# A change to a kernel

A Trainium2 kernel in raw Bass. Each change is traced through the code before it is run; then its result is given, and at the end why.

## The inputs

The reference program's inputs, by name, type and shape:

~~~text
L0_attn_x: float32 [2, 1024, 512]
L0_attn_Wq: float32 [512, 512]
L0_attn_bq: float32 [512]
L0_attn_Wk: float32 [512, 16]
L0_attn_bk: float32 [16]
L0_attn_Wv: float32 [512, 16]
L0_attn_bv: float32 [16]
L0_attn_Wo: float32 [512, 512]
L0_attn_bo: float32 [512]
L0_ffn_w_gate_up: float32 [2752, 512]
L0_ffn_w_down: float32 [512, 1376]
L1_attn_Wq: float32 [512, 512]
L1_attn_Wk: float32 [512, 128]
L1_attn_Wv: float32 [512, 128]
L1_attn_Wo: float32 [512, 512]
L1_ffn_W_base: float32 [512, 512]
L1_ffn_b_base: float32 [512]
L1_ffn_W_router: float32 [8, 512]
L1_ffn_lora_A: float32 [8, 16, 512]
L1_ffn_lora_B: float32 [8, 512, 16]
~~~

## The kernel

This version passes the check below. Parts that the changes do not touch are left out, as marked.

~~~python
from contextlib import ExitStack
import concourse.bass as bass
from concourse import mybir
ALU = mybir.AluOpType
ACT = mybir.ActivationFunctionType
BF16 = mybir.dt.bfloat16
F32 = mybir.dt.float32
F32R = mybir.dt.float32r
U32 = mybir.dt.uint32
AX_X = mybir.AxisListType.X
P = 128
B, N, D = 2, 1024, 512
T = B * N
TT = T // P
KC = D // P
CH = 512
NCH = T // CH
# ... lines 18 to 22 left out
TPC = CH // P
# ... lines 24 to 38 left out
HI_LAG = 2
# ... lines 40 to 44 left out
HALF = P // 2
XN_RING = [4, TT]
NX = TPC * HG
MAX_END = [1.0, 0.95]
LAST_MAX_END = [0.42, 0.0]
AHEAD = [6, NX]
FIRST_PROJ = [7, 2]
STEPS_PER_QUAD = 3
# ... lines 53 to 62 stand in the diff
    kts = TPC * (qc + 1) if causal else KT
    heads = (0, 2, 1, 3) if n == GROUPS - 1 and not causal else range(HG)
    return [(kt, h, max(0, kt - TPC * qc) * P if causal else 0) for kt in range(kts) for h in heads]
def weight_views(t, j):
    w = width_f(j)
    gu = KC * 2 * P
    return (t[:, 0:gu].rearrange("p (q c) -> p q c", c=P)[:, :, 0:w], t[0:w, gu:gu + D])
def row0(h):
# ... lines 71 to 81 left out
        before = [(n - 1, 1, None, None)] if n else []
# ... lines 83 to 86 left out
            for i, norm in enumerate(NORMS):
                first = first + r[0][2 + step * i:2 + step * (i + 1)] + [norm]
            first = first + r[0][2 + step * len(NORMS):]
        blocks.append(first[:2] + before + first[2:] + r[1][:2] + [(n, 0, None, None)] + r[1][2:])
    blocks[-1].append((B * NG - 1, 1, None, None))
    return blocks
def maxima_in_product(i, k, count):
    j = 4 * (i - FIRST_MAX_AT) + k - 1
# ... lines 95 to 102 stand in the diff
    w = max_width(causal, c, qt)
    return P if w == P else 2 * P if w == 2 * P else CH if w <= CH else 2 * CH
def masked_by_vector(causal, c):
    return causal and c > 0
def norms_through(causal):
    items = [item for block in max_blocks(causal) for item in block]
    return items.index(NORMS[-1]) + 1
def tail_ring():
# ... lines 111 to 113 left out
def build(nc, x, wq0, bq0, wk0, bk0, wv0, bv0, wo0, bo0, wgu, wdn, wq1, wk1, wv1, wo1,
          wbase, bbase, wrt, la, lb, rcos, rsin, out):
    ctx = ExitStack()
    with ctx:
        def sb(name, shape, dt=F32):
            return ctx.enter_context(nc.sbuf_tensor(name, shape, dt))
        def sem(name):
            return ctx.enter_context(nc.semaphore(name))
# ... lines 122 to 124 left out
        acc = sb("acc", [P, TT, D])
        xnT = sb("xnT", [P, KC, T])
# ... lines 127 to 139 left out
        stats = sb("stats", [P, TT, 6])
# ... lines 141 to 145 left out
        with ExitStack() as own:
# ... lines 147 to 154 left out
            x_hi = fb("x_hi", [P, 2, KC, CH], F32R)
            x_lo = fb("x_lo", [P, 2, KC, CH], F32R)
# ... lines 157 to 159 left out
        NQ = KC + 1
# ... lines 161 to 212 left out
        q32 = [region(CH) for _ in range(NQ)]
# ... lines 214 to 242 left out
        assert used[0] <= AR - 2 * KC * D
        ps = ctx.enter_context(nc.psum_tensor("ps", [P, 8 * CH], F32))
        def bank(i, n=1):
            return ps[:, i * CH:(i + n) * CH]
        def sems(l):
            names = (
                     "eps_done sqrt_done xn_ready xn_T xnT_ready acc_biased q_ready q32_ready rope_done hi_done rest_ready mid_done "
                     "lo_done p_masked v_ready v_done v_slot_ready s_ready p_ready pv_done o_copied x_ready "
# ... lines 251 to 257 stand in the diff
            S["q_out"] = [sem(f"q_out{m}_{l}") for m in range(NQ)]
            S["slot_in"] = [sem(f"slot_in{u}_{l}") for u in range(SLOTS)]
            S["m_in"] = [sem(f"m_in{c}_{l}") for c in range(QC)]
            S["o_out"] = [sem(f"o_out{c}_{l}") for c in range(QC)]
            S["raw_in"] = [sem(f"raw_in{i}_{l}") for i in range(2 - 2 * l)]
            S["stored"] = [sem(f"stored{i}_{l}") for i in range(8 * l)]
            S["wo_in"] = sem(f"wo_in_{l}")
            S["wf_in"] = sem(f"wf_in_{l}")
            S["wr_in"] = sem(f"wr_in_{l}")
            S["wp_in"] = sem(f"wp_in_{l}")
            return S
        L = [sems(0), sems(1)]
        x_in = [sem(f"x_in{g}") for g in range(NCH)]
        rope_in = sem("rope_in")
        bias_in = [sem("bias_in0"), sem("bias_in1")]
        swap = [i ^ 1 for i in range(32)]
        const_a = sem("const_a")
        const_b = sem("const_b")
        iota_done = sem("iota_done")
        sel_made = sem("sel_made")
        dve_chain = sem("dve_chain")
        KVW = [DH, NG * DH]
        V_STEPS = [NCH, TT]
        per_group = [sum(len(main_items(l == 1, c)) for c in range(QC)) for l in (0, 1)]
        group_quads = [n // HG for n in per_group]
# ... lines 283 to 288 stand in the diff
            def load_output_weight(l):
                sp.dma_start(w_o[:, :, :], (wo0, wo1)[l].rearrange("(k p) n -> p k n", p=P)).then_inc(L[l]["wo_in"], 16)
            def load_projections(l):
                S = L[l]
                wq, wk, wv = ((wq0, wk0, wv0), (wq1, wk1, wv1))[l]
                kw = KVW[l]
                r = "(k p) n -> p k n"
                sp.dma_start(w_q[:, :, :], wq.rearrange(r, p=P)).then_inc(S["wp_in"], 16)
# ... lines 297 to 304 left out
            def load_ffn0(js):
                S = L[0]
                for j in js:
# ... lines 308 to 310 left out
                    if j >= 2:
                        sp.wait_ge(S["w_ready"], j - 1)
                    for g in range(2):
                        sp.dma_start(gu[:, :, g, 0:w], wgu[:, g * F + j * P:g * F + j * P + w].rearrange("(k p) n -> p k n", p=P)).then_inc(S["raw_in"][j % 2], 16)
                    sp.dma_start(raw[0:w, GU:GU + D], wdn[j * P:j * P + w, :]).then_inc(S["raw_in"][j % 2], 16)
            def load_ffn1():
                S = L[1]
                r = "(k p) n -> p k n"
                sp.dma_start(w_ar[:, :, 0:E * R], la.rearrange(r, p=P)).then_inc(S["wr_in"], 16)
                sp.dma_start(w_ar[:, :, E * R:E * R + E], wrt.rearrange(r, p=P)).then_inc(S["wr_in"], 16)
                sp.dma_start(w_base, wbase.rearrange(r, p=P)).then_inc(S["wf_in"], 16)
# ... lines 322 to 328 stand in the diff
                    p = part1[m][:, s, :] if l else part0[m][:, s, :].bitcast(F32)
                    rows = slice(s * DH, (s + 1) * DH)
                    cols = slice(cc * CH, (cc + 1) * CH)
                    if m < KC:
                        h0 = b * H + m * (P // DH)
                        dst, src = qparts[l][h0:h0 + P // DH, rows, cols], p
                    elif l == 0:
                        dst, src = kparts[l][b:b + 1, rows, cols], p[0:DH, :]
# ... lines 337 to 380 left out
            def store_o(l, n, c):
# ... lines 382 to 384 left out
                for h in range(HG):
                    head = n % NG * HG + h
                    r = head % (P // DH) * DH
                    sp.dma_start(xnT[r:r + DH, head // (P // DH), b * N + c * CH:b * N + (c + 1) * CH],
# ... lines 389 to 391 left out
            def attention(l):
# ... lines 393 to 411 left out
                for n in range(GROUPS):
# ... lines 413 to 420 left out
                    store_o(l, n, 1)
                    if l == 0 and n == 2:
                        sp.wait_ge(S["q_ready"], NCH * NQ)
                        load_projections(1)
                    if l == 0 and n == GROUPS - 4:
                        sp.wait_ge(S["wo_ready"], 1)
                        load_output_weight(1)
# ... lines 428 to 434 stand in the diff
            load_projections(0)
            load_ffn0(range(W_SLOTS + 2, FT))
            for l in (0, 1):
                S = L[l]
                if l == 1:
                    sp.wait_ge(L[0]["y2_ready"], TT)
                    load_ffn1()
# ... lines 442 to 451 left out
        def _(pool):
# ... lines 453 to 471 left out
            for l in (0, 1):
                S = L[l]
                pool.wait_ge(S["lo_done"], NQ)
# ... lines 475 to 487 left out
                def low(c):
                    pool.wait_ge(S["xo_hi_done"], KC * (c + 1))
                    pool.tensor_tensor(xo_lo[:, c % 2, :, :], xnT[:, :, c * CH:(c + 1) * CH], xo_hi[:, c % 2, :, :].bitcast(F32),
                                       ALU.subtract).then_inc(S["xo_ready"], 1)
                at = 0
                for n in range(GROUPS):
                    for c in range(QC):
                        if c == 1 and 1 <= n <= TT // 2:
# ... lines 496 to 498 left out
                            for t in (2 * n - 2, 2 * n - 1):
                                pool.tensor_tensor(acc[:, t, :], acc[:, t, :], bias_o[:, :], ALU.add).then_inc(S["acc_biased"], 1)
                        if (n, c) == (GROUPS - 5, 0):
                            pool.wait_ge(S["wo_hi_done"], KC)
                            pool.tensor_tensor(wo_lo[:, :, :], w_o[:, :, :], wo_hi[:, :, :].bitcast(F32), ALU.subtract).then_inc(S["wo_ready"], 1)
# ... lines 504 to 522 left out
        def _(act):
            for l in (0, 1):
# ... lines 525 to 528 left out
                def copy_T(g):
                    for t in range(g * TPC, (g + 1) * TPC):
                        act.wait_ge(S["xn_T"], t + 1)
                        src = bank(T_BANKS[t % 4] if l else 4 + t % 4)
                        act.activation(xnT[:, :, t * P:(t + 1) * P], src.rearrange("p (k q) -> p k q", k=KC), ACT.Copy).then_inc(S["xnT_ready"], 1)
                def copy_hl(g):
                    for t in range(g * TPC, (g + 1) * TPC):
                        act.wait_ge(S["hl_ready"], t + 1)
                        act.activation(hl[:, t, :], bank(3 + t % 4)[:, 0:E * R + E], ACT.Copy).then_inc(S["hl_sb"], 1)
# ... lines 538 to 541 left out
                    copy_T(1)
                    copy_T(2)
                    deviation(1, 3)
                    copy_hl(0)
                    copy_T(3)
                    for g in range(1, NCH):
                        copy_hl(g)
                if l == 0:
# ... lines 550 to 555 stand in the diff
                        if r and n < W_SLOTS - 1:
                            act.wait_ge(S["slot_free"], (W_SLOTS - 1) * NCH * (r - 1) + (W_SLOTS - 1) * (NCH - 1) + n + 1)
                        elif r:
                            act.wait_ge(S["y_ready"], TT * r)
                        for raw, hi in zip(weight_views(w_raw[:, j % 2, :], j), weight_views(w_hi[:, n, :], j)):
                            act.activation(hi, raw, ACT.Copy).then_inc(S["whi_done"], 1)
                    def gate(r, c, n):
                        j = ROUNDS[r][n]
                        w = width_f(j)
                        act.wait_ge(S["gu_ready"], NCH * W_SLOTS * r + c * len(ROUNDS[r]) + n + 1)
                        act.activation(sil[0:w, n % 2, :], bank(n % 2)[0:w, :], ACT.Silu).then_inc(S["silu_done"], 1)
# ... lines 567 to 573 stand in the diff
                    for r, js in enumerate(ROUNDS):
                        for c in range(NCH):
                            after = c == NCH - 1 and r < len(ROUNDS) - 1
                            gate(r, c, 0)
                            if r == 0 and c < NCH - 1:
                                copy_T(c + 1)
                            x_high(c + 1)
                            gate(r, c, 1)
# ... lines 582 to 585 left out
                            if len(js) > 2:
                                gate(r, c, 2)
                            if after:
                                for j in ROUNDS[r + 1][1:]:
                                    w_high(j)
                else:
                    act.wait_ge(S["gap_done"], 1)
                    act.activation(egap, gap, ACT.Exp).then_inc(S["egap_done"], 1)
# ... lines 594 to 600 stand in the diff
                    dst = part1[m][0:rows, 0, :] if l else part0[m][0:rows, 0, :]
# ... lines 602 to 614 stand in the diff
                    src = bank(i % 3)
                    if l == 0:
                        rows = 2 * DH if m == KC else P
                        bias = bias_q[:, m:m + 1] if m < KC else bias_kv[:, 0:1]
                        high(i, src, bias if m < KC else bias_kv[0:DH, 0:1])
                        act.activation(q32[m][0:rows, :], src[0:rows, :], ACT.Identity, bias=bias).then_inc(S["q32_ready"], 1)
                    else:
                        act.activation(q32[m], src, ACT.Copy).then_inc(S["q32_ready"], 1)
                def split(i):
                    if HI_LAG <= i < NCH * NQ + HI_LAG:
                        high_roped(i - HI_LAG)
                    if i > HI_LAG:
                        middle(i - HI_LAG - 1)
                def copy_hwT(t):
                    act.wait_ge(S["hwT_ready"], t + 1)
                    act.activation(hwT[:, t % HWT_RING, :], bank(7)[:, 0:P], ACT.Copy).then_inc(S["hwT_sb"], 1)
                def copy_v(t):
                    b, kt = divmod(t, KT)
                    act.wait_ge(S["v_ready"], t + 1)
                    src = bank(7)[:, 0:KVW[1]].rearrange("p (h d) -> p h d", h=NG)
                    act.activation(v_all[:, b * NG:(b + 1) * NG, kt, 0:DH], src, ACT.Copy).then_inc(S["v_done"], 1)
                if l == 0:
                    for i in range(NCH * NQ):
                        whole(i)
                else:
                    for i in range(NQ):
                        whole(i)
                    copy_hwT(0)
                    copied = NQ
                    for t in range(TT):
# ... lines 645 to 660 stand in the diff
                act.sem_inc(S["p_ready"], SP_RING)
                def xo_high(c, k):
                    if c < QC:
                        act.wait_ge(S["x_done"], norms_through(l == 1))
                    else:
                        act.wait_ge(S["on_ready"], (c - QC) * KC + k + 1)
                        act.wait_ge(S["y2_ready"], (c - 1) * TPC)
                    act.activation(xo_hi[:, c % 2, k, :], xnT[:, k, c * CH:(c + 1) * CH], ACT.Copy).then_inc(S["xo_hi_done"], 1)
                def attend():
                    local = 0
                    halves = 0
                    def copy_o(n, c, through):
                        act.wait_ge(S["pv_done"], through + PQ)
                        act.wait_ge(S["o_out"][c], (n + 1) * O_BYTES)
                        act.activation(o_sb[c], bank(7), ACT.Copy).then_inc(S["o_copied"], 1)
                    before = None
                    for n in range(GROUPS):
                        for c in range(QC):
                            for i, (kt, h, q0) in enumerate(main_items(l == 1, c, n)):
# ... lines 680 to 685 stand in the diff
                                if i == COPY_AT and before:
                                    copy_o(*before)
                                if n == GROUPS - 6 and c == 0 and h == 0:
                                    if kt == 0:
                                        act.wait_ge(S["wo_in"], 16)
                                    if kt < KC:
                                        act.activation(wo_hi[:, kt, :], w_o[:, kt, :], ACT.Copy).then_inc(S["wo_hi_done"], 1)
                                if n == GROUPS - 2 and h == 0 and halves < 2 * KC:
                                    xo_high(*divmod(halves, KC))
                                    halves += 1
                            before = (n, c, local // HG)
# ... lines 697 to 700 left out
                        xo_high(c, k)
                    if l == 0 and c == QC:
                        deviation(1, 0)
        @block.vector
        def _(dve):
            made = [0]
            def chained(ins):
                ins.then_inc(dve_chain, 1)
# ... lines 709 to 720 stand in the diff
                wait_chain()
                dve.tensor_scalar(var[:, q], mv[:, q, 1], EPS, None, ALU.add).then_inc(S["eps_done"], 1)
            def normalise(l, g):
                S = L[l]
                ts = range(g * TPC, (g + 1) * TPC)
                q = slice(g * TPC, (g + 1) * TPC)
                dve.wait_ge(S["sqrt_done"], g + 1)
                chained(dve.reciprocal(rstd[:, q], std[:, q]))
                wait_chain()
                chained(dve.tensor_tensor(nwt[:, q], rstd[:, q], rstd[:, q], ALU.mult))
                wait_chain()
                chained(dve.tensor_tensor(std[:, q], nwt[:, q], var[:, q], ALU.mult))
                wait_chain()
                chained(dve.tensor_scalar(nwt[:, q], std[:, q], -0.5, 1.5, ALU.mult, ALU.add))
                wait_chain()
                chained(dve.tensor_tensor(std[:, q], rstd[:, q], nwt[:, q], ALU.mult))
                wait_chain()
                for t in ts:
                    if t >= XN_RING[l]:
                        dve.wait_ge(S["xn_T"], t - XN_RING[l] + 1)
                    dve.tensor_scalar(xn[l][t % XN_RING[l]], acc[:, t, :], mv[:, t, 0:1], std[:, t:t + 1], ALU.subtract,
                                      ALU.mult).then_inc(S["xn_ready"], 1)
            for l in (0, 1):
                S = L[l]
                if l == 0:
                    def x_low(i):
                        c = i % NCH
# ... lines 748 to 753 stand in the diff
                        last = None
                        for raw, hi, lo in zip(weight_views(w_raw[:, j % 2, :], j), weight_views(w_hi[:, n, :], j),
                                               weight_views(w_lo[:, n, :], j)):
                            last = dve.tensor_tensor(lo, raw, hi.bitcast(F32), ALU.subtract)
                        last.then_inc(S["w_ready"], 1)
                    def hidden(r, c, n):
                        w = width_f(ROUNDS[r][n])
                        i = NCH * W_SLOTS * r + c * len(ROUNDS[r]) + n + 1
                        dve.wait_ge(S["silu_done"], i)
                        dve.tensor_tensor(hid[0:w, n % 2, :], sil[0:w, n % 2, :], bank(2 + n % 2)[0:w, :], ALU.mult).then_inc(S["prod_done"], 1)
                        dve.wait_ge(S["prod_done"], i)
                        dve.tensor_copy(h_hi[0:w, n % 2, :], hid[0:w, n % 2, :]).then_inc(S["hhi_done"], 1)
                        dve.wait_ge(S["hhi_done"], i)
                        dve.tensor_tensor(h_lo[0:w, n % 2, :], hid[0:w, n % 2, :], h_hi[0:w, n % 2, :].bitcast(F32),
                                          ALU.subtract).then_inc(S["hid_done"], 1)
# ... lines 769 to 780 stand in the diff
                    for r, js in enumerate(ROUNDS):
                        for c in range(NCH):
                            after = c == NCH - 1 and r < len(ROUNDS) - 1
                            hidden(r, c, 0)
                            hidden(r, c, 1)
                            if r == 0 and c < 2:
                                first_moments(c + 2)
                            if r < len(ROUNDS) - 1 or c < NCH - 1:
                                x_low(NCH * r + c + 1)
# ... lines 790 to 795 left out
                            for t in range(c * TPC, (c + 1) * TPC):
                                dve.wait_ge(S["y_ready"], TT * r + t + 1)
                                dve.tensor_tensor(acc[:, t, :], acc[:, t, :], bank(4 + t % TPC), ALU.add).then_inc(S["y_evac"], 1)
# ... lines 799 to 803 left out
                else:
# ... lines 805 to 811 left out
                    dve.tensor_tensor(gap, top[:, :, 1], top[:, :, 0], ALU.subtract).then_inc(S["gap_done"], 1)
# ... lines 813 to 842 left out
                        dve.tensor_tensor(hw[:, t, :].rearrange("p (e r) -> p e r", e=E),
                                          hl[:, t, 0:E * R].rearrange("p (e r) -> p e r", e=E), g, ALU.mult).then_inc(S["hw_done"], 1)
                if l:
                    dve.wait_ge(rope_in, 32)
                def take_v(c):
                    dve.wait_ge(S["v_ready"], c + 1)
                    src = bank(7)[:, 0:2 * DH * TPC].rearrange("p (t d) -> p t d", t=TPC)
# ... lines 850 to 856 stand in the diff
                    wait_chain()
                    chained(dve.tensor_tensor(q32[m], q32[m], rope_cos[:, pos], ALU.mult))
                    chained(dve.tensor_tensor(rest[m], rest[m], rope_sin[:, pos], ALU.mult))
# ... lines 860 to 877 stand in the diff
                    src = bank(3 + 2 * (j % 2), 2)
                    dve.wait_ge(S["x_ready"], j + 1)
                    if n is None:
                        o = xnT[:, h:h + 2, c * CH:(c + 1) * CH]
                        dve.tensor_tensor(o, o, src.rearrange("p (k q) -> p k q", k=2), ALU.mult).then_inc(S["x_done"], 1)
                        return
                    if qt is not None:
# ... lines 885 to 892 left out
                    dve.scalar_tensor_tensor(low, src[0:NX, 0:P], -1.0, hi if l else hi.bitcast(F32), ALU.mult,
                                             ALU.subtract).then_inc(S["m_ready"], 1)
# ... lines 895 to 911 left out
                def base_evac(t):
                    dve.wait_ge(S["b_ready"], t + 1)
                    dve.tensor_tensor(acc[:, t, :], acc[:, t, :], bank(3 + t % 4), ALU.add).then_inc(S["b_evac"], 1)
                def roped(i):
                    if i < NCH * NQ:
                        rope(i)
                    if HI_LAG <= i < NCH * NQ + HI_LAG:
                        remainder(i - HI_LAG)
                    if i > HI_LAG:
                        lowest(i - HI_LAG - 1)
                first = max_blocks(l == 1)[0]
                count = min(first.index((0, 0, None, None)) + AHEAD[l] - 1, len(first))
                if l:
                    for t in range(TT):
                        for r in ROPES[t][:-1]:
                            roped(r)
                        base_evac(t)
                        roped(ROPES[t][-1])
# ... lines 930 to 937 stand in the diff
                            for j in maxima_in_product(i, k, count):
# ... lines 939 to 948 stand in the diff
                        dve.wait_ge(S["o_out"][c % QC], (groups + 1) * O_BYTES)
                    dve.reciprocal(inv[:, c0:c1, :], inv[:, c0:c1, :]).then_inc(S["inv_ready"], 1)
                for n, block_ in enumerate(max_blocks(l == 1)):
                    if n == GROUPS - 4:
                        invert(0, QC, NG)
                    for item in block_[done if n == 0 else 0:]:
                        maximum(done, *item)
                        done += 1
                ring = tail_ring()
                def norm(c):
                    for k in range(KC):
                        r = ring.index(("norm", c, k))
                        dve.wait_ge(S["norm_ready"], c - QC + 1)
                        o = xnT[:, k, c * CH:(c + 1) * CH]
                        dve.tensor_tensor(o, o, bank(3 + r % 4), ALU.mult).then_inc(S["on_ready"], 1)
                def low(c):
                    dve.wait_ge(S["xo_hi_done"], KC * (c + 1))
                    dve.tensor_tensor(xo_lo[:, c % 2, :, :], xnT[:, :, c * CH:(c + 1) * CH], xo_hi[:, c % 2, :, :].bitcast(F32),
                                      ALU.subtract).then_inc(S["xo_ready"], 1)
                def evac(t0, t1):
                    for t in range(t0, t1):
# ... lines 970 to 972 left out
                        if l == 0:
                            dve.tensor_tensor(acc[:, t, :], acc[:, t, :], src, ALU.add).then_inc(S["y2_evac"], 1)
                        else:
                            if t >= 8:
                                dve.wait_ge(S["stored"][t % 8], 16)
                            dve.tensor_tensor(res[t % 8], acc[:, t, :], src, ALU.add).then_inc(S["y2_evac"], 1)
# ... lines 979 to 1008 left out
        def _(pe):
# ... lines 1010 to 1014 left out
            for l in (0, 1):
                S = L[l]
                def transpose_x(t):
                    pe.wait_ge(S["xn_ready"], t + 1)
                    if t >= 4:
                        pe.wait_ge(S["xnT_ready"], t - 3)
# ... lines 1021 to 1024 left out
                if l == 0:
                    for t in range(TPC):
                        transpose_x(t)
                    pe.sem_inc(S["hid_done"], 1)
                    pe.sem_inc(S["y_evac"], 1)
                    def chunk_of_round(r, js, c):
                        p = c % 2
                        base = NCH * W_SLOTS * r + c * len(js)
                        def down(n):
                            w = width_f(js[n])
                            pe.wait_ge(S["hid_done"], base + n + 2)
                            if n == 0:
                                pe.wait_ge(S["y_evac"], TT * r + c * TPC + 1)
                                pe.wait_ge(S["xnT_ready"], min(TT, (c + 2) * TPC))
                            for t in range(TPC):
                                q = slice(t * P, (t + 1) * P)
                                last = passes(bank(4 + t), h_hi[0:w, n % 2, q], h_lo[0:w, n % 2, q], w_hi[0:w, n, GU:GU + D],
                                              w_lo[0:w, n, GU:GU + D], n == 0, n == len(js) - 1)
                                if n == len(js) - 1:
# ... lines 1044 to 1056 stand in the diff
                            last.then_inc(S["gu_ready"], 1)
                            if n == 0 and r == 0 and c < NCH - 1:
                                pe.wait_ge(S["y_evac"], c * TPC + 1)
                                for t in range((c + 1) * TPC, (c + 2) * TPC):
                                    transpose_x(t)
                            if n >= 1:
                                down(n - 1)
                        down(len(js) - 1)
# ... lines 1065 to 1067 left out
                else:
                    def lora_in(g):
                        for t in range(g * TPC, (g + 1) * TPC):
                            pe.wait_ge(S["xnT_ready"], t + 1)
# ... lines 1072 to 1075 left out
                            for k in range(KC):
                                last = pe.matmul(bank(3 + t % 4)[:, 0:E * R + E], xnT[:, k, t * P:(t + 1) * P], w_ar[:, k, :],
# ... lines 1078 to 1088 left out
                    def base_product(t):
                        if t >= 4:
                            pe.wait_ge(S["b_evac"], t - 3)
                        for k in range(KC):
                            pe.matmul(bank(3 + t % 4), xnT[:, k, t * P:(t + 1) * P], w_base[:, k, :], start=(k == 0), stop=False)
# ... lines 1094 to 1119 left out
                def tail_step(step):
                    unit, k = divmod(step, KC)
# ... lines 1122 to 1147 left out
                starts = [sum(len(b) for b in blocks[:n]) for n in range(GROUPS)]
# ... lines 1149 to 1197 left out
                        at.append(before + (0 if causal else cost * k0 // w))
                        before += cost if closes else 0
                    return [OFFSET[l] + a * MAX_END[l] * group_items / max(1, before) for a in at]
                def first_piece(piece):
                    j, n = piece[:2]
                    if n is not None and j == starts[n] and piece[-2]:
                        pe.wait_ge(S["slot_in"][n % SLOTS], (n // SLOTS + 1) * (16 * 12))
                if l == 0:
# ... lines 1206 to 1212 stand in the diff
                        pe.wait_ge(S["y_evac"], TT * len(ROUNDS) + 1)
                    for t in range(TPC):
                        last = pe.transpose(bank(7)[:, 2 * DH * t:2 * DH * (t + 1)], q32[KC][0:2 * DH, t * P:(t + 1) * P],
                                            ident[0:2 * DH, 0:2 * DH])
                    last.then_inc(S["v_ready"], 1)
                def value_product(t):
                    pe.wait_ge(*((S["v_done"], t) if t else (S["hwT_sb"], TT)))
                    for k in range(KC):
                        last = pe.matmul(bank(7)[:, 0:kw], xnT[:, k, t * P:(t + 1) * P], w_kv[:, k, kw:2 * kw],
# ... lines 1222 to 1228 stand in the diff
                        wide = P if m < KC or l else 2 * kw
                        w = w_q[:, k, m * P:(m + 1) * P] if m < KC else w_kv[:, k, 0:wide]
                        last = pe.matmul(bank(i % 3)[0:wide, :], w, xnT[:, k, c * CH:(c + 1) * CH],
                                         start=(k == 0), stop=(k == KC - 1))
                    if k1 == KC:
                        last.then_inc(S["q_ready"], 1)
                first = pieces(0, 0, cut(0))
                count = min(cut(0), len(blocks[0]))
# ... lines 1237 to 1239 left out
                        todo.sort(key=lambda piece: piece[5])
                    for piece in todo:
                        if piece[0] == 0 and piece[-2]:
                            pe.wait_ge(S["slot_in"][0], 16 * 12)
                            pe.wait_ge(*((S["b_evac"], TT) if l else (S["y_evac"], TT * len(ROUNDS) + 1)))
                        max_piece(*piece)
                if l == 0:
                    for i in range(NCH * NQ):
# ... lines 1248 to 1256 stand in the diff
                        product(i)
                        base_product(i)
                    for i in range(3, NQ):
                        product(i)
                    transpose_hw(0)
                    for t in range(TT):
                        if t < TT - 1:
                            transpose_hw(t + 1)
# ... lines 1265 to 1277 stand in the diff
                    pending = []
                    local = 0
                    masked = 0
                    def pv_quad():
                        quad = [pending.pop(0) for _ in range(HG)]
                        pe.wait_ge(S["p_ready"], quad[-1][0] + 1 + SP_RING)
                        if quad[-1][1]:
                            pe.wait_ge(S["p_masked"], quad[-1][1])
# ... lines 1286 to 1291 left out
                    for n in range(GROUPS):
# ... lines 1293 to 1300 left out
                            steps = [a * LAST_MAX_END[l] for a in pace(todo)]
                            tail_at = 0
                        done = 0
                        i_g = 0
                        for c in range(QC):
                            items = main_items(causal, c, n)
                            nkt = len(items) // HG
                            for i, (kt, h, q0) in enumerate(items):
# ... lines 1309 to 1314 stand in the diff
                                    mm = pe.matmul(bank(slot)[:, q0:CH], k_slot1[u][0:ROWS[1] + MROWS, kt * P:(kt + 1) * P],
                                                   q_slot1[u][0:ROWS[1] + MROWS, c, h, q0:CH], start=True, stop=True)
                                else:
                                    r = row0(h)
                                    mm = pe.matmul(bank(slot)[:, q0:CH], k_slot[u][r:r + ROWS[0] + MROWS, kt * P:(kt + 1) * P].bitcast(F32R),
                                                   q_slot[u][r:r + ROWS[0] + MROWS, c, h % 2, q0:CH].bitcast(F32R), start=True, stop=True,
                                                   tile_position=(r, 0))
                                mm.then_inc(S["s_ready"], 1)
                                pending.append((local, masked, n, c, kt, h, q0, nkt))
                                local += 1
                                i_g += 1
                                while done < len(todo) and (steps[done] < i_g or i_g == group_items):
# ... lines 1327 to 1336 left out
                    while pending:
# ... lines 1338 to 1375 left out
~~~

## The check

Each version is built for the chip and then run in the instruction-level simulator with its race detector on. The run must end, and the outputs must be finite and agree with the reference within bounds. A version can fail by a data race, a semaphore race, a deadlock, NaN or inf, wrong values, a read of memory that it has not written, or a refusal by the build. The simulator fills memory that was never written with NaN and refuses most reads of bytes that still belong to an earlier tile. The race detector takes semaphore waits and drains, with what follows from them, as order. Queue order serves between TensorE's matmuls and transposes, except in the row-tile case below; on another engine it does not order a compute instruction's write after an earlier compute instruction's read, whatever the distance. It also counts as data races, when nothing orders them, two engines on one PSUM bank and 32-partition quadrant, reads included; two matmuls from different row tiles of one tiling mode into one bank and quadrant; and two Pool instructions in which different Q7 cores both read or both write the same 16 partitions, the cores being counted from each operand's start partition. A wait on an engine's compute instruction covers its earlier compute instructions. Most reads of SBUF or PSUM bytes last written under another tensor's name are refused, padding included.

## Change 1, to the kernel above

~~~diff
--- before.py
+++ after.py
@@ -53,10 +53,14 @@
 O_BYTES = 128
 T_BANKS = (0, 1, 2, 7)
 HWT_RING = 8
-ROPES = [[0, 1], [2], [3, 4], [5], [6, 7], [8], [9, 10], [11], [12], [13], [14], [15], [16], [17], [18], [19]]
+ROPES = [[0, 1], [2, 3], [4], [5, 6], [7], [8, 9], [10, 11], [12, 13], [14], [15, 16], [17], [18], [19], [20], [21], [22]]
+PRODUCTS = [[5], [6, 7], [8], [9, 10], [11], [12, 13], [14], [15, 16], [17], [18, 19], [], [], [], [], [], []]
 FIRST_MAX_AT = 13
 ROWS_AT = [17, 20]
 LOAD_AT = [13, 17]
+def block_of(i):
+    c, r = divmod(i, KC + 1)
+    return c, (r + KC) % (KC + 1)
 def width_f(j):
     return min(P, F - j * P)
 def main_items(causal, qc, n=0):
@@ -95,8 +99,8 @@
     return range(j, min(j + 2, count)) if i >= FIRST_MAX_AT and k % 2 else range(0)
 def maxima_behind_value(t, count):
     return range(t * count // TT, (t + 1) * count // TT)
-def product_behind(t):
-    return range(KC + 1 + t, KC + 2 + t) if KC + 1 + t < NCH * (KC + 1) else range(0)
+def products_through(t):
+    return KC + 1 + sum(len(p) for p in PRODUCTS[:t + 1])
 def max_width(causal, qc, qt):
     return (TPC * qc + qt + 1) * P if causal else N
 def segment(causal, c, qt):
@@ -251,7 +255,7 @@
                      "x_done mhi_done m_ready inv_ready norm_ready on_ready y2_ready y2_evac wo_hi_done "
                      "wo_ready xo_hi_done xo_ready ").split()
             names += ((
-                     "gu_ready silu_done prod_done hhi_done hid_done whi_done w_ready xhi_done xc_ready slot_free y_ready "
+                     "gu_ready silu_done prod_done hhi_done hid_done whi_done w_ready xhi_done xc_ready x0_hi x0_lo slot_free y_ready "
                      "y_evac ").split(), (
                      "hl_ready hl_sb gap_done egap_done hw_done hwT_ready hwT_sb b_ready b_evac ").split())[l]
             S = {n: sem(f"{n}_{l}") for n in names}
@@ -283,6 +287,9 @@
         block = ctx.enter_context(nc.Block())
         @block.sync
         def _(sp):
+            def load_first_x():
+                for t in range(TPC):
+                    sp.dma_start(acc[:, t, :], x[t * P:(t + 1) * P, :]).then_inc(x_in[0], 16)
             def load_x(g):
                 sp.dma_start(acc[:, g * TPC:(g + 1) * TPC, :],
                              x[g * CH:(g + 1) * CH, :].rearrange("(t p) d -> p t d", p=P)).then_inc(x_in[g], 16)
@@ -322,7 +329,7 @@
                 sp.dma_start(w_lb, lb).then_inc(S["wf_in"], 16)
             def store_parts(l, i):
                 S = L[l]
-                c, m = divmod(i, NQ)
+                c, m = block_of(i)
                 b, cc = divmod(c, QC)
                 sp.wait_ge(S["lo_done"], i + 1)
                 for s in range(PARTS[l]):
@@ -428,7 +435,10 @@
                         sp.wait_ge(S["acc_biased"], TT)
                         sp.dma_start(bias_o[:, :], bbase.partition_broadcast(P)).then_inc(bias_in[1], 16)
             for g in range(NCH):
-                load_x(g)
+                if g:
+                    load_x(g)
+                else:
+                    load_first_x()
                 if g < W_SLOTS:
                     load_ffn0([g])
             load_ffn0(range(W_SLOTS, W_SLOTS + 2))
@@ -550,6 +560,10 @@
                     def x_high(c):
                         act.wait_ge(S["xnT_ready"], min(TT, (c + 1) * TPC))
                         act.activation(x_hi[:, c % 2, :, :], xnT[:, :, c % NCH * CH:(c % NCH + 1) * CH], ACT.Copy).then_inc(S["xhi_done"], 1)
+                    def x_high_first():
+                        act.wait_ge(S["xnT_ready"], TPC)
+                        for k in range(KC):
+                            act.activation(x_hi[:, 0, k, :], xnT[:, k, 0:CH], ACT.Copy).then_inc(S["xhi_done" if k == KC - 1 else "x0_hi"], 1)
                     def w_high(j):
                         r, n = divmod(j, W_SLOTS)
                         act.wait_ge(S["raw_in"][j % 2], 48 * (j // 2 + 1))
@@ -567,7 +581,7 @@
                     deviation(0, 0)
                     w_high(0)
                     copy_T(0)
-                    x_high(0)
+                    x_high_first()
                     w_high(1)
                     deviation(0, 1)
                     w_high(2)
@@ -594,7 +608,7 @@
                 if l == 0:
                     act.wait_ge(S["wp_in"], 16 * 6)
                 def high(i, src, bias):
-                    c, m = divmod(i, NQ)
+                    c, m = block_of(i)
                     rows = DH if (m == KC and l == 0) else P
                     if c:
                         act.wait_ge(S["q_out"][m], c * (16 * PARTS[l]))
@@ -602,13 +616,13 @@
                     act.activation(dst, src[0:rows, :], ACT.Identity, bias=bias).then_inc(S["hi_done"], 1)
                 def high_roped(i):
                     act.wait_ge(S["rope_done"], i + 1)
-                    high(i, q32[i % NQ], 0.0)
+                    high(i, q32[block_of(i)[1]], 0.0)
                 def middle(i):
-                    m = i % NQ
+                    m = block_of(i)[1]
                     act.wait_ge(S["rest_ready"], i + 1)
                     act.activation(part1[m][:, 1, :], rest[m], ACT.Copy).then_inc(S["mid_done"], 1)
                 def whole(i):
-                    c, m = divmod(i, NQ)
+                    c, m = block_of(i)
                     if c:
                         act.wait_ge(S["rest_ready"] if l else S["lo_done"], i - NQ + 1)
                     act.wait_ge(S["q_ready"], i + 1)
@@ -645,16 +659,15 @@
                         if t < TT - 1:
                             copy_hwT(t + 1)
                         for r in ROPES[t]:
-                            while copied < NCH * NQ and copied < NQ + t and copied <= r + 2:
+                            while copied < products_through(t - 1) and copied <= r + 2:
                                 whole(copied)
                                 copied += 1
                             split(r)
                     for t in range(TT):
                         copy_v(t)
-                        if t < HI_LAG + 1:
-                            split(NCH * NQ + t)
                 group_items = per_group[l]
-                act.wait_ge(S["lo_done"], NCH * NQ)
+                if l:
+                    act.wait_ge(S["lo_done"], NCH * NQ)
                 act.wait_ge(S["v_ready"], V_STEPS[l])
                 for c in range(QC):
                     act.sem_inc(S["o_out"][c], O_BYTES)
@@ -680,6 +693,8 @@
                                 act.wait_ge(S["s_ready"], local + 1)
                                 if h == 0:
                                     act.wait_ge(S["pv_done"], local // HG + 1)
+                                if l == 0 and local < KC:
+                                    act.wait_ge(S["lo_done"], NCH * NQ - KC + 1 + local)
                                 act.activation(prob[local % P_RING][:, q0:CH], bank(local % SP_RING)[:, q0:CH],
                                                ACT.Exp, scale=SCALE).then_inc(S["p_ready"], 1)
                                 local += 1
@@ -709,12 +724,16 @@
                 made[0] += 1
             def wait_chain():
                 dve.wait_ge(dve_chain, made[0])
+            def tile_stats(g):
+                for t in range(g * TPC, (g + 1) * TPC):
+                    chained(dve.bn_stats(stats[:, t, :], acc[:, t, :]))
             def moments(l, g):
+                tile_stats(g)
+                aggregate(l, g)
+            def aggregate(l, g):
                 S = L[l]
                 ts = range(g * TPC, (g + 1) * TPC)
                 q = slice(g * TPC, (g + 1) * TPC)
-                for t in ts:
-                    chained(dve.bn_stats(stats[:, t, :], acc[:, t, :]))
                 wait_chain()
                 for t in ts:
                     chained(dve.bn_aggr(mv[:, t, :], stats[:, t, :]))
@@ -748,6 +767,11 @@
                         dve.wait_ge(S["xhi_done"], i + 1)
                         dve.tensor_tensor(x_lo[:, c % 2, :, :], xnT[:, :, c * CH:(c + 1) * CH], x_hi[:, c % 2, :, :].bitcast(F32),
                                           ALU.subtract).then_inc(S["xc_ready"], 1)
+                    def x_low_first():
+                        for k in range(KC):
+                            dve.wait_ge(*((S["xhi_done"], 1) if k == KC - 1 else (S["x0_hi"], k + 1)))
+                            dve.tensor_tensor(x_lo[:, 0, k, :], xnT[:, k, 0:CH], x_hi[:, 0, k, :].bitcast(F32),
+                                              ALU.subtract).then_inc(S["xc_ready" if k == KC - 1 else "x0_lo"], 1)
                     def w_low(j):
                         n = j % W_SLOTS
                         dve.wait_ge(S["whi_done"], 2 * (j + 1))
@@ -769,12 +793,17 @@
                     def first_moments(g):
                         dve.wait_ge(x_in[g], 16)
                         moments(0, g)
-                    first_moments(0)
+                    for t in range(TPC):
+                        dve.wait_ge(x_in[0], 16 * (t + 1))
+                        chained(dve.bn_stats(stats[:, t, :], acc[:, t, :]))
+                    aggregate(0, 0)
                     normalise(0, 0)
                     w_low(0)
-                    first_moments(1)
+                    dve.wait_ge(x_in[1], 16)
+                    tile_stats(1)
                     dve.wait_ge(S["xnT_ready"], TPC)
-                    x_low(0)
+                    x_low_first()
+                    aggregate(0, 1)
                     w_low(1)
                     normalise(0, 1)
                     w_low(2)
@@ -850,7 +879,7 @@
                     k0 = c % QC * TPC
                     dve.tensor_copy(v_all[:, c // QC, k0:k0 + TPC, 0:DH], src[:, :, DH:2 * DH]).then_inc(S["v_done"], 1)
                 def rope(i):
-                    c, m = divmod(i, NQ)
+                    c, m = block_of(i)
                     pos = slice(c % QC * CH, (c % QC + 1) * CH)
                     dve.wait_ge(S["q32_ready"], i + 1)
                     chained(dve.stream_shuffle(rest[m], q32[m], swap))
@@ -860,18 +889,18 @@
                     wait_chain()
                     dve.tensor_tensor(q32[m], q32[m], rest[m], ALU.add).then_inc(S["rope_done"], 1)
                 def lower(i):
-                    m = i % NQ
+                    m = block_of(i)[1]
                     rows = DH if m == KC else P
                     dve.wait_ge(S["hi_done"], i + 1)
                     dve.wait_ge(S["q32_ready"], i + 1)
                     dve.tensor_tensor(part0[m][0:rows, 1, :], q32[m][0:rows, :], part0[m][0:rows, 0, :].bitcast(F32),
                                       ALU.subtract).then_inc(S["lo_done"], 1)
                 def remainder(i):
-                    m = i % NQ
+                    m = block_of(i)[1]
                     dve.wait_ge(S["hi_done"], i + 1)
                     dve.tensor_tensor(rest[m], q32[m], part1[m][:, 0, :], ALU.subtract).then_inc(S["rest_ready"], 1)
                 def lowest(i):
-                    m = i % NQ
+                    m = block_of(i)[1]
                     dve.wait_ge(S["mid_done"], i + 1)
                     dve.tensor_tensor(part1[m][:, 2, :], rest[m], part1[m][:, 1, :], ALU.subtract).then_inc(S["lo_done"], 1)
                 def maximum(j, n, c, qt, h):
@@ -930,8 +959,6 @@
                     for t in range(TT):
                         for j in maxima_behind_value(t, count):
                             maximum(j, *first[j])
-                        if t < HI_LAG + 1:
-                            roped(NCH * NQ + t)
                 else:
                     for i in range(NCH * NQ):
                         for k in range(KC):
@@ -939,10 +966,9 @@
                                 maximum(j, *first[j])
                             if k == 1 and i:
                                 lower(i - 1)
-                        if i >= NQ and i % NQ == 0:
-                            take_v(i // NQ - 1)
+                        if i % NQ == 1:
+                            take_v(i // NQ)
                     lower(NCH * NQ - 1)
-                    take_v(NCH - 1)
                 done = count
                 def invert(c0, c1, groups):
                     for c in range(c0, c1):
@@ -1044,13 +1070,16 @@
                                     last.then_inc(S["y_ready"], 1)
                             if n < len(js) - 1:
                                 last.then_inc(S["slot_free"], 1)
-                        pe.wait_ge(S["xc_ready"], NCH * r + c + 1)
+                        if r or c:
+                            pe.wait_ge(S["xc_ready"], NCH * r + c + 1)
                         for n, j in enumerate(js):
                             w = width_f(j)
                             pe.wait_ge(S["w_ready"], j + 1)
                             pe.wait_ge(S["hid_done"], base + max(1, n))
                             for g in range(2):
                                 for k in range(KC):
+                                    if r == c == n == g == 0:
+                                        pe.wait_ge(*((S["xc_ready"], 1) if k == KC - 1 else (S["x0_lo"], k + 1)))
                                     f0 = (2 * k + g) * P
                                     last = passes(bank(2 * g + n % 2)[0:w, :], w_hi[:, n, f0:f0 + w], w_lo[:, n, f0:f0 + w],
                                                   x_hi[:, p, k, :], x_lo[:, p, k, :], k == 0, k == KC - 1)
@@ -1206,7 +1235,7 @@
                     pe.wait_ge(S["hid_done"], NCH * FT + 1)
                 kw = KVW[l]
                 def transpose_v(c):
-                    pe.wait_ge(S["q32_ready"], (c + 1) * NQ)
+                    pe.wait_ge(S["q32_ready"], c * NQ + 1)
                     if c:
                         pe.wait_ge(S["v_done"], c)
                     else:
@@ -1222,7 +1251,7 @@
                                          start=(k == 0), stop=(k == KC - 1))
                     last.then_inc(S["v_ready"], 1)
                 def product(i, k0=0, k1=KC):
-                    c, m = divmod(i, NQ)
+                    c, m = block_of(i)
                     if i >= 3 and k0 == 0:
                         pe.wait_ge(S["q32_ready"], i - 2)
                     for k in range(k0, k1):
@@ -1248,9 +1277,8 @@
                         for k in range(KC):
                             product(i, k, k + 1)
                             first_maxima(maxima_in_product(i, k, count))
-                        if i >= NQ and i % NQ == 0:
-                            transpose_v(i // NQ - 1)
-                    transpose_v(NCH - 1)
+                        if i % NQ == 1:
+                            transpose_v(i // NQ)
                 else:
                     pe.wait_ge(S["wf_in"], 16 * 2)
                     for i in range(3):
@@ -1265,13 +1293,12 @@
                         lora_product(t)
                         if t < TT - 3:
                             base_product(t + 3)
-                        for i in product_behind(t):
+                        for i in PRODUCTS[t]:
                             product(i)
                     for t in range(TT):
                         value_product(t)
                         first_maxima(maxima_behind_value(t, count))
                 pe.wait_ge(S["v_done"], V_STEPS[l])
-                pe.wait_ge(S["q32_ready"], NCH * NQ)
                 pe.sem_inc(S["o_copied"], 1)
                 pe.sem_inc(S["pv_done"], PQ)
                 def attend():
@@ -1309,6 +1336,8 @@
                                 if i == 0:
                                     pe.wait_ge(S["m_in"][c], (n + 1) * (16 * M_DMAS[l]))
                                 slot = local % SP_RING
+                                if local < 2:
+                                    pe.wait_ge(S["q32_ready"], NCH * NQ - 1 + local)
                                 pe.wait_ge(S["p_ready"], local + 1)
                                 masked += causal and kt >= TPC * c
                                 if causal:
~~~

### Trace

**Step 1. Hunks in order.**
1. `ROPES` is regrouped and now covers 0..22. `PRODUCTS` and `block_of` are new.
2. `product_behind` becomes `products_through`.
3. Layer 0 gains the semaphores `x0_hi` and `x0_lo`.
4. `load_first_x` issues four DMAs into `acc[:, 0..3, :]`, all on `x_in[0]`.
5. `store_parts` uses `block_of`. The first load is replaced by `load_first_x`.
6. `x_high_first` writes `x_hi[:, 0, k, :]` in four activations.
7. `high`, `high_roped`, `middle` and `whole` use `block_of`.
8. The ACT copy bound changes. The trailing `split` calls go. The `lo_done` wait in layer 0 is spread over the first four exponentials.
9. DVE `moments` is split into `tile_stats` and `aggregate`. `x_low_first` is new. The first statistics wait on `x_in[0]` tile by tile.
10. DVE `rope`, `lower` and the like use `block_of`. `take_v` moves to `i % NQ == 1`.
11. PE waits per k on `x0_lo`. `transpose_v` moves and waits for less. `PRODUCTS[t]` replaces `product_behind`. The final `q32_ready` wait moves to `local < 2`.

**Step 2. Block order.** With KC = 4, `block_of(0)` = (0, 4), `block_of(1)` = (0, 0), `block_of(5)` = (1, 4) and `block_of(19)` = (3, 3). Every chunk still holds m = 0..4 once, and i and i-5 share m. Distances in the reuse waits such as `i - NQ + 1` therefore hold. The key/value block comes first in each chunk.

**Step 3. Does layer 0's value transpose read finished data?** `transpose_v(c)` runs after products 1, 6, 11 and 16 and waits `c * NQ + 1`, that is 1, 6, 11, 16. Those are `whole(0)`, `whole(5)`, `whole(10)` and `whole(15)`, all with m = 4. Can `whole(5)` overwrite `q32[4]` under the transpose? It waits `q_ready` 6, posted by product 5, which PE issues after `transpose_v(0)`; a wait on a PE instruction covers its earlier ones. `take_v(0)` at DVE i = 1 waits `v_ready` 1, which needs products 0 and 1, ACT, and the `y_evac` counts, whose increments by DVE come earlier in DVE's own program. No cycle forms. Bank 7 is guarded by `y_evac` for c = 0 and by `v_done` afterwards.

**Step 4. Layer 1's rope schedule.** Products flatten to 5..19 and ropes to 0..22, so lowest(19) is reached at 22. Trips:
- t=0: product 5 needs `q32_ready` 3; ACT has already run `whole(0..4)`. ACT's bound is 5, so nothing is copied.
- t=1: bound 6. At r=3, `whole(5)` needs `rest_ready` 1 (remainder(0), at r=2) and `q_ready` 6 (PE at t=0).
- t=3: products 9 and 10 need `whole(6)` and `whole(7)`. `whole(6)` comes at t=2, r=4; `whole(7)` at t=3, r=5, with `rest_ready` 3 from r=4 and `q_ready` 8 from t=1.
- t=5: products 12 and 13 need `whole(9)` (r=7) and `whole(10)` (r=8, `q_ready` 11 from t=3).
- t=8: bound 17, r=14: `whole(15)` and `whole(16)` need `rest_ready` 11 and 12, from r=12 and r=13.
- t=9: products 18 and 19 need `whole(15)` and `whole(16)`, both from t=8. Bound 18 admits `whole(17)` at r=15.
- t=10: bound 20, r=17: `whole(18)` and `whole(19)` need `rest_ready` 14 and 15, from r=15 and r=16.

`base_evac(t)` and `b_evac` keep their distance. No trip waits on a later one.

**Step 5. DVE reuse of `rest[m]`.** Does rope(5) overwrite bytes that lowest(0) may still read? lowest(0) issues at r=3. rope(4) then issues chained work and calls `wait_chain()`, which covers lowest(0). That distance does not depend on the new grouping.

**Step 6. Removed `q32_ready` wait in PE.** The last products sit in banks i % 3: 17 in bank 2, 18 in bank 0, 19 in bank 1. Score 0 waits for 19, so `whole(18)` has left bank 0, and `whole(17)` bank 2. Score 1 waits for 20. This fits a ring starting at bank 0, and later scores follow those waits.

**Step 7. Layer 0's spread `lo_done`.** Exponential `local` waits for 17 + local, so local 3 and everything after it has 20. lower(16..19) are m = 0..3. Which region each `prob` tile aliases is in left-out lines, so only the pattern is seen: one block freed per tile, with the transposes covered by `v_ready` 4. DVE reaches lower(19) without attention, so there is no hang.

**Step 8. First x split.** ACT raises `x0_hi` to 3, then `xhi_done` to 1. DVE waits 1, 2, 3, then `xhi_done` 1, and posts `x0_lo` 1, 2, 3 and `xc_ready` 1. PE waits in the same sequence at r = c = n = g = 0; for g = 1 everything has arrived. Later counts of `xhi_done` and `xc_ready` are unchanged. `aggregate(0, 1)` comes after `x_low_first`, whose ACT source precedes `deviation(0, 1)`, so no loop arises. `wait_chain()` in `aggregate` covers the earlier `bn_stats`.

**Step 9. The loads on `x_in[0]`.** The writer issues, for t = 0..3 with no wait between:
`sp.dma_start(acc[:, t, :], x[t * P:(t + 1) * P, :]).then_inc(x_in[0], 16)`.
The reader is:
`dve.wait_ge(x_in[0], 16 * (t + 1))`, then `bn_stats(stats[:, t, :], acc[:, t, :])`.
The waits are 16, 32, 48, 64. Does 16 mean that tile 0 landed? All four DMAs are in flight on one semaphore. The Trainium skill's DMA page says that each of up to 16 engines posts its own +1, that completion is not FIFO per issuing engine, and that with two DMAs in flight on one semaphore the later one's early completions can fill the count. With 128 partitions k = 16: ten increments from tile 0 and six from tile 1 reach 16 while six engines of tile 0 are outstanding. The one queue of SP therefore closes nothing.

Does another wait order it? Before the first `bn_stats` the only new wait is this one. The wait at 64 equals all four DMAs and is sound, but it comes after three reads.

**Step 10. Comparison with the printed waits.** `raw_in` waits 48 for three DMAs, `wp_in` waits 16 * 6 and `slot_in` waits 16 * 12. Each of these is a whole total. `stored` keeps one semaphore for each of eight stores in flight. Partial totals over DMAs in flight appear only in the new loop, where waits 16, 32 and 48 can be met by different increments. `acc` tiles 0..2 are then read without a proven landing, but the wait itself is the first thing that is wrong.

**Step 11. Weighing.** The rope schedule, transpose order, per-k split and PSUM handover close on printed waits. Step 7 depends partly on hidden aliasing. The remaining fault is step 9, met at the first DVE waits: increments of four unordered DMAs can meet a partial count. It should be reported as a semaphore race, ahead of the data race it implies. The main doubt is whether the detector takes DMAs of one queue as ordered in completion; if so, a pass is the likely alternative.

Verdict before the run: it fails with a semaphore race (chance of passing: 24 in 100).

### Result

The version failed with a semaphore race.

~~~text
SemaphoreRace: DVE (I-7670) waits for semaphore $233 x_in0 >= 16, which can be met by SP (I-52) (incremented it to 16) and also by SP (I-55) (incremented it to 64): on hardware the wait may pass after either.
~~~

## Trying a fix

Step 9 found this. DVE's wait x_in0 >= 16 is its t = 0 wait; SP (I-52) and SP (I-55), counts 16 and 64, are the first and fourth loads. Each of the four loads in flight needs its own semaphore; waiting for 64 would undo the tile-by-tile start.

~~~diff
--- before.py
+++ after.py
@@ -273,4 +273,5 @@
         L = [sems(0), sems(1)]
         x_in = [sem(f"x_in{g}") for g in range(NCH)]
+        x0_in = [x_in[0]] + [sem(f"x0_in{t}") for t in range(1, TPC)]
         rope_in = sem("rope_in")
         bias_in = [sem("bias_in0"), sem("bias_in1")]
@@ -290,5 +291,5 @@
             def load_first_x():
                 for t in range(TPC):
-                    sp.dma_start(acc[:, t, :], x[t * P:(t + 1) * P, :]).then_inc(x_in[0], 16)
+                    sp.dma_start(acc[:, t, :], x[t * P:(t + 1) * P, :]).then_inc(x0_in[t], 16)
             def load_x(g):
                 sp.dma_start(acc[:, g * TPC:(g + 1) * TPC, :],
@@ -795,5 +796,5 @@
                         moments(0, g)
                     for t in range(TPC):
-                        dve.wait_ge(x_in[0], 16 * (t + 1))
+                        dve.wait_ge(x0_in[t], 16)
                         chained(dve.bn_stats(stats[:, t, :], acc[:, t, :]))
                     aggregate(0, 0)
~~~

Each first-chunk semaphore now receives exactly one load's 16 increments, so a wait for 16 proves that its tile has landed before bn_stats reads it. Three semaphores are added: x_in0 is $233 and eleven more follow up to dve_chain, likely $244, so the new top is likely $247 and should fit unless the block takes many. A fault in the left-out prob aliasing or handover lines could still show. Chance of passing: 80 in 100.

The patched version passed the check.

The run confirms that a semaphore for each of the four first loads removes the race, and that the three added ones fit; it does not show how they are numbered, and the patched version was not run on a chip. The patch cures the fault: `bn_stats` still starts tile by tile and the loads stay in flight together. It gives up only three semaphores, and the printed lines show no other place to mend.

## Why change 1 failed

The deciding rule is on the Trainium skill's DMA page: up to 16 engines each post +1 and finish independently, so DMAs sharing a semaphore can fill a partial count before the first has landed. The kernel before the change issued one load of chunk 0 on `x_in[0]`, with 16 as its full count.

On a chip. `bn_stats` could read stale partitions of `acc`. The page reports such stale reads on trn2 in a test program; this kernel was not run on a chip.

The trace in hindsight. The verdict before the run was right. Steps 9 and 10 decided it, and they hold.

Step 7 rested on left-out aliasing of `prob`, and step 6 on an unprinted `SP_RING`. The doubt in step 11, whether one queue orders DMA completions for the detector, is settled for a partial count on a semaphore that the DMAs in flight share: there it does not. The patched version keeps the rope, transpose and per-k changes and passes, so the check accepts them together; no run tested any of them alone.

To carry over. When one load is split into several DMAs so that a consumer can start on the first piece, check that each piece has a semaphore of its own, or that every increment a partial wait does not count is ordered after that wait or after the increments that it counts. A partial count over DMAs in flight together on one semaphore does not say which piece has landed, even when one queue issued them.
